# A change to a kernel

A Trainium2 kernel in raw Bass. Each change is traced through the code before it is run; then its result is given, and at the end why.

## The inputs

From the reference program:

~~~python
kernel_name = 'mk_decoder_preln_d1_seqx_r8_791d06'
~~~

The reference program's inputs, by name, type and shape:

~~~text
x: float32 [64, 128, 128]
ctx_1024: float32 [64, 77, 128]
L0_attn_Wq: float32 [128, 1024]
L0_attn_Wk: float32 [128, 1024]
L0_attn_Wv: float32 [128, 1024]
L0_attn_Wo: float32 [1024, 128]
L0_attn_proj: float32 [64, 64]
L0_xattn_ln_l_w: float32 [128]
L0_xattn_ln_l_b: float32 [128]
L0_xattn_ln_c_w: float32 [128]
L0_xattn_ln_c_b: float32 [128]
L0_xattn_Wq: float32 [128, 1024]
L0_xattn_Wkv: float32 [128, 2048]
L0_xattn_Wo: float32 [1024, 128]
L0_xattn_bo: float32 [128]
L0_ffn_weight: float32 [128, 128]
~~~

## The kernel

This version passes the check below. Parts that the changes do not touch are left out, as marked.

~~~python
import concourse.bass as bass
from concourse import mybir
from contextlib import ExitStack
def decoder_layer(nc, x, ctx_in, wq1, wk1, wv1, wo1, proj, lnl_w, lnl_b, lnc_w, lnc_b,
                  wq2, wkv2, wo2, bo2, w_ffn, out):
    F32 = mybir.dt.float32
    F32R = mybir.dt.float32r
    ALU = mybir.AluOpType
    ACT = mybir.ActivationFunctionType
    AX = mybir.AxisListType
    NB, S, D = x.shape
    C = ctx_in.shape[1]
    HD = proj.shape[0]
    NH = wq1.shape[1] // HD
    NP = NH // 2
    GB = 4
    NG = NB // GB
    W = GB * S
# ... lines 19 to 22 left out
    NQ = NH // QH
# ... lines 24 to 30 left out
    with stack:
# ... lines 32 to 38 left out
        causal = sb("causal", [128, 1, S])
# ... lines 40 to 54 left out
        def variance(dve, parts, n, a, b, halves, done, mean, var):
# ... lines 56 to 58 left out
            dve.tensor_tensor(sq_sum[p], st6[p, :, 2], st6[p, :, 5], ALU.add).then_inc(halves, 1)
# ... lines 60 to 62 left out
            dve.scalar_tensor_tensor(sq_dif[p], m_dif[p], a / 4, m_dif[p], ALU.mult, ALU.mult).then_inc(halves, 1)
            dve.wait_ge(halves, 2 * n + 2)
            dve.tensor_tensor(var[p, :, 0], var_part[p], sq_dif[p], ALU.add).then_inc(done, 1)
# ... lines 66 to 80 left out
        def ln_power(pool, n):
            pool.wait_ge(ln_v, n + 1)
            pool.tensor_tensor(r1[:, :, 0], t1[:, :, 0], minus_half[:, 0:GB], ALU.pow).then_inc(ln_r, 1)
# ... lines 84 to 113 left out
        def norm_apply(pool, norm, src, dst, parts, g, ready):
# ... lines 115 to 120 left out
            pool.tensor_tensor(dst[p], dst[p], norm.factor[p].broadcast_to([parts, GB, D]), ALU.mult)\
                .then_inc(ready, 1)
# ... lines 123 to 129 left out
        rawv2 = phase_a.enter_context(nc.sbuf_tensor("rawv2", [D, INNER], F32))
        rawo2 = phase_a.enter_context(nc.sbuf_tensor("rawo2", [128, NP * D], F32))
        ffn_t, ffn_gt, ffn_lt = (phase_a.enter_context(nc.sbuf_tensor(n, [D, D], F32)) for n in
                                 ("ffn_t", "ffn_gt", "ffn_lt"))
        PS = stack.enter_context(nc.psum_tensor("PS", [128, 8, 512], F32))
# ... lines 135 to 144 left out
        split_b = ((w_in["wv2"], rawv2, wv2_hi, wv2_lo), (w_in["wo2"], rawo2, wo2_hi, wo2_lo))
        def high_split(act, matrices):
            for loaded, src, hi, _ in matrices:
                act.wait_ge(loaded, 16)
                act.activation(hi[:], src[:], ACT.Copy).then_inc(s_hi, 1)
        def low_split(dve, matrices, before):
            for i, (_, src, hi, lo) in enumerate(matrices):
                dve.wait_ge(s_hi, before + i + 1)
                dve.tensor_tensor(lo[:], src[:], hi[:].bitcast(F32), ALU.subtract).then_inc(s_lo, 1)
        prep_stack = ExitStack()
        with prep_stack:
# ... lines 156 to 159 left out
            rawo1 = psb("rawo1", [128, NP * D])
# ... lines 161 to 163 left out
            NT = NP // 4
            NM = NH // 4
            T_BANKS = P_BANKS = 4
# ... lines 167 to 169 left out
            for hi, lo in ((wq1_hi, wq1_lo), (wk1_hi, wk1_lo)):
                for c in range(0, NP, 4):
# ... lines 172 to 175 left out
            with nc.Block() as block:
# ... lines 177 to 197 left out
                def _(pool):
                    pool.memset(projbd[:], 0.0).then_inc(zeroed, 1)
                    pool.memset(ident[:], 0.0).then_inc(zeroed, 1)
                    pool.memset(causal[:], 1.0).then_inc(zeroed, 1)
# ... lines 202 to 205 left out
                    pool.affine_select(out=causal[:, 0, :], in_=causal[:, 0, :], compare_op=ALU.is_ge, fill=0.0,
                                       base=0, pattern=[[1, S]], channel_multiplier=-1).then_inc(consts, 1)
                    ln_power(pool, 0)
                @block.tensor
                def _(pe):
                    def transposes(i):
                        pe.wait_ge(raw_in[i], 16)
                        for c in range(NT):
# ... lines 214 to 216 left out
                            for k in range(4):
                                at = (4 * c + k) * 128
                                mm = pe.transpose(PS[:, n % T_BANKS, k * 128:(k + 1) * 128], raw[i][:, at:at + 128],
                                                  ident[:])
                            mm.then_inc(t_mm, 1)
# ... lines 222 to 225 left out
                    def with_proj(i):
                        pe.wait_ge(t_cp, (i + 1) * NT)
                        for c in range(NT):
                            b = product_bank(i * NT + c)
                            for k in range(4):
                                at = (4 * c + k) * 128
                                mm = pe.matmul(b[:, k * 128:(k + 1) * 128], wt[i][:, at:at + 128], projbd[:],
                                               start=True, stop=True)
                            mm.then_inc(p_mm, 1)
# ... lines 235 to 243 left out
                    for n in range(NM):
                        b = product_bank(2 * NT + n)
                        for k in range(4):
                            h = (n // 2) * 8 + n % 2 + 2 * k
                            r, at = HD * (h % 2), (h // 2) * 128
                            mm = pe.matmul(b[:, k * 128:(k + 1) * 128], wt[3][r:r + HD, at:at + 128],
                                           wt[2][r:r + HD, at:at + 128], start=True, stop=True)
                        mm.then_inc(p_mm, 1)
# ... lines 252 to 254 left out
                def _(act):
# ... lines 256 to 259 left out
                    act.dma_start(projbd[0:HD, 0:HD], proj).then_inc(w_in["proj"], 16)
                    act.dma_start(projbd[HD:128, HD:128], proj).then_inc(w_in["proj"], 16)
                    def copy_transposes(i):
                        for c in range(NT):
                            n = i * NT + c
                            act.wait_ge(t_mm, n + 1)
                            act.activation(wt[i][:, c * 512:(c + 1) * 512], PS[:, n % T_BANKS, :], ACT.Copy)\
                               .then_inc(t_cp, 1)
                    def high_parts(ns):
                        for n in ns:
                            act.wait_ge(p_mm, n + 1)
                            act.activation(dests[n][0], PS[:, T_BANKS + n % P_BANKS, :], ACT.Copy).then_inc(p_hi, 1)
# ... lines 272 to 274 left out
                    high_split(act, split_a)
# ... lines 276 to 279 left out
                    act.activation(ffn_t[:], PS[:, 0, 0:D], ACT.Copy).then_inc(t_cp, 1)
                @block.vector
                def _(dve):
                    def low_parts(ns):
                        for n in ns:
                            hi, lo = dests[n]
                            dve.wait_ge(p_hi, n + 1)
                            dve.tensor_tensor(lo, PS[:, T_BANKS + n % P_BANKS, :], hi.bitcast(F32), ALU.subtract)\
                               .then_inc(p_lo, 1)
                    low_parts(range(2 * NT))
                    dve.wait_ge(x_in[0], 16)
                    ln_factor(dve, 0, 0)
                    low_split(dve, split_a, 0)
                    ln_apply(dve, 0, 0)
                    low_parts(range(2 * NT, len(dests)))
        with ExitStack() as pa:
            def asb(name, shape, dt=F32):
                return pa.enter_context(nc.sbuf_tensor(name, shape, dt))
            def asem(name):
                return pa.enter_context(nc.semaphore(name))
# ... lines 300 to 308 stand in the diff
            on = asb("a_on", [128, 2, GB, 2, HD])
            ot_hi, ot_lo = asb("a_ot_hi", [128, W], F32R), asb("a_ot_lo", [128, W], F32R)
            acc_sb = asb("a_acc_sb", [D, W])
            B_QK, B_MISC, B_A, B_O, B_OT, B_ACC = 0, 1, 2, 4, 6, 7
            q_proj, k_proj = asem("q_proj"), asem("k_proj")
# ... lines 314 to 319 stand in the diff
            ot_done, wo_done = asem("ot_done"), asem("wo_done")
            othi_done, otlo_done = asem("othi_done"), asem("otlo_done")
            v_mm = asem("v_mm")
            misc_free = asem("misc_free")
            acc_evac, fin_done = asem("acc_evac"), asem("fin_done")
            xt_done, xthi_done, cur_ready = asem("xt_done"), asem("xthi_done"), asem("cur_ready")
            ones_set = asem("ones_set")
            N_PRO = 1 + GB
            def use(g, first, p, kind):
                i = p + (1 if p > 3 else 0)
                if kind == "xt":
                    i = 4
                if not first and (p > 1 or kind == "fin"):
                    i += 1
                return (N_PRO if first else 10 * g + 4) + (i if not (kind == "fin") else 2)
            def split3(pe, dst, w_hi, w_lo, x_hi, x_lo, start=True, stop=True):
                pe.matmul(dst, w_hi, x_hi, start=start, stop=False)
                pe.matmul(dst, w_hi, x_lo, start=False, stop=False)
                return pe.matmul(dst, w_lo, x_hi, start=False, stop=stop)
            def v_bank(b, i):
                return B_A + b if i is None else B_MISC
            def v_args(b, half, hi, lo):
                s, c = slice(b * S, (b + 1) * S), slice(half * HALF, (half + 1) * HALF)
                return hi[:, s], lo[:, s], wv1_hi[:, c], wv1_lo[:, c]
            with nc.Block() as block:
# ... lines 345 to 349 left out
                def _(pe):
                    def xt_transposes(g, i):
                        pe.wait_ge(xn_ready, g + 1)
                        if not (isinstance(i, int) and i == 0):
                            pe.wait_ge(misc_free, i)
                        for b in range(GB):
                            mm = pe.transpose(PS[:, B_MISC, b * S:(b + 1) * S], xn[:, b, :], ident[:])
                        mm.then_inc(xt_done, 1)
                    def v_half(b, half, hi, lo, i):
                        if i is not None:
                            pe.wait_ge(misc_free, i)
                        split3(pe, PS[:, v_bank(b, i), :], *v_args(b, half, hi, lo)).then_inc(v_mm, 1)
                    def proj_step(p, w_hi, w_lo, hi, lo, done):
                        c = slice(p * 128, (p + 1) * 128)
                        split3(pe, PS[:, B_QK, :], w_hi[:, c], w_lo[:, c], hi[:], lo[:]).then_inc(done, 1)
                    def wo_step(p):
                        split3(pe, PS[:, B_ACC, :], wo1_hi[:, p * D:(p + 1) * D], wo1_lo[:, p * D:(p + 1) * D], ot_hi[:], ot_lo[:],
                               start=(p == 0), stop=(p == NP - 1)).then_inc(wo_done, 1)
                    def fin_transposes(i, n):
                        pe.wait_ge(acc_evac, n)
                        pe.wait_ge(misc_free, i)
                        for b in range(GB):
                            mm = pe.transpose(PS[:, B_MISC, b * S:(b + 1) * S], acc_sb[:, b * S:(b + 1) * S], ident[:])
                        mm.then_inc(fin_done, 1)
                    def ot_transposes(p):
                        for b in range(GB):
                            mm = pe.transpose(PS[:, B_OT, b * S:(b + 1) * S],
                                              on[:, p % 2, b, :, :].rearrange("s h d -> s (h d)"), ident[:])
                        mm.then_inc(ot_done, 1)
                    def group(g, first, last):
                        for p in range(NP):
                            u = NP * g + p
                            begin = first and p == 0
# ... lines 383 to 417 stand in the diff
                            if p == 0:
# ... lines 419 to 439 stand in the diff
                    v_half(0, 0, xtn_hi, xtn_lo, None)
                    v_half(1, 0, xtn_hi, xtn_lo, None)
                    pe.wait_ge(fq_done, 1)
                    proj_step(0, wk1_hi, wk1_lo, xtn_hi, xtn_lo, k_proj)
                    v_half(2, 0, xtn_hi, xtn_lo, None)
                    v_half(3, 0, xtn_hi, xtn_lo, None)
                    group(0, True, False)
                    with pe.Fori(1, NG - 1) as g:
# ... lines 448 to 455 stand in the diff
                    fin_transposes(use(NG - 1, False, 3, "v") + 1, NG)
                @block.scalar
                def _(act):
                    def exp_step(u1, mm, e, read, negative, done):
                        act.wait_ge(mm, u1)
                        if read is not None:
                            act.wait_ge(*read)
                        act.activation(e[:], PS[:, B_QK, :], ACT.Relu, scale=-1.0).then_inc(negative, 1)
                        act.wait_ge(negative, u1)
                        act.activation(e[:], e[:], ACT.Exp, scale=-1.0).then_inc(done, 1)
                    def v_evac(b, half, n, bank=B_MISC):
                        act.wait_ge(v_mm, n)
                        act.activation(v[:, b, half * NP:(half + 1) * NP, 0:HD],
                                       PS[:, bank, :].rearrange("s (h d) -> s h d", d=HD),
                                       ACT.Copy).then_inc(misc_free, 1)
                    def ot_hi_step(n):
                        act.wait_ge(ot_done, n)
                        act.activation(ot_hi[:], PS[:, B_OT, :], ACT.Copy).then_inc(othi_done, 1)
                    def xt_hi_evac(n):
                        act.wait_ge(xt_done, n)
                        act.activation(xtn_hi[:], PS[:, B_MISC, :], ACT.Copy).then_inc(xthi_done, 1)
                    def copy_over():
                        act.activation(xt_hi[:], xtn_hi[:].bitcast(F32), ACT.Copy)
                        act.activation(xt_lo[:], xtn_lo[:].bitcast(F32), ACT.Copy).then_inc(cur_ready, 1)
# ... lines 480 to 497 stand in the diff
                                v_evac(p, 1, u + GB + 1)
# ... lines 499 to 516 stand in the diff
                    act.wait_ge(misc_free, 1)
                    copy_over()
                    v_evac(2, 0, 3, v_bank(2, None))
                    v_evac(3, 0, 4, v_bank(3, None))
                    group(0, True, False)
                    with act.Fori(1, NG - 1) as g:
                        group(g, False, False)
                    group(NG - 1, False, True)
                    act.wait_ge(wo_done, NP * NG - 1)
                    ot_hi_step(NP * NG)
                    acc_to_sbuf(NG)
# ... lines 528 to 547 stand in the diff
                        dve.tensor_scalar(den[:, :, :, 0], o[:, :, :, HD], EPS_DEN, None, ALU.add).then_inc(den_done, 1)
                        dve.wait_ge(den_done, n)
                        dve.reciprocal(rden[:], den[:]).then_inc(rden_done, 1)
                        dve.wait_ge(rden_done, n)
                        if wait_ot is not None:
                            dve.wait_ge(ot_done, wait_ot)
                        dve.tensor_tensor(on[:, p % 2].rearrange("s b h d -> s h b d"), o[:, :, :, 0:HD],
                                          rden[:].broadcast_to([128, 2, GB, HD]), ALU.mult).then_inc(norm_done, 1)
                    def ot_lo_step(n):
                        dve.wait_ge(othi_done, n)
                        dve.tensor_tensor(ot_lo[:], PS[:, B_OT, :], ot_hi[:].bitcast(F32), ALU.subtract)\
                           .then_inc(otlo_done, 1)
                    def xt_lo_evac(n):
                        dve.wait_ge(xthi_done, n)
                        dve.tensor_tensor(xtn_lo[:], PS[:, B_MISC, :], xtn_hi[:].bitcast(F32), ALU.subtract)\
                           .then_inc(misc_free, 1)
                    def residual(g, n):
                        dve.wait_ge(fin_done, n)
                        xs = X[:, bass.ts(g, GB), :]
                        dve.tensor_tensor(xs, PS[:, B_MISC, :].rearrange("s (b d) -> s b d", d=D), xs, ALU.add)\
                           .then_inc(misc_free, 1)
                    def signs():
                        dve.wait_ge(t_cp, 4 * NP // 4 + 1)
                        dve.tensor_scalar(ffn_gt[:], ffn_t[:], 0.0, None, ALU.is_gt).then_inc(sign_gt, 1)
                        dve.tensor_scalar(ffn_lt[:], ffn_t[:], 0.0, None, ALU.is_lt).then_inc(sign_lt, 1)
                        dve.wait_ge(sign_gt, 1)
                        dve.wait_ge(sign_lt, 1)
                        dve.tensor_tensor(sign_t[:], ffn_gt[:], ffn_lt[:], ALU.subtract).then_inc(sign_done, 1)
                    def group(g, first, last):
                        for p in range(NP):
                            u = NP * g + p
# ... lines 579 to 622 stand in the diff
        with ExitStack() as pb:
            def bsb(name, shape, dt=F32):
                return pb.enter_context(nc.sbuf_tensor(name, shape, dt))
            def bsem(name):
                return pb.enter_context(nc.semaphore(name))
            cy = bsb("b_cy", [D, GC])
            ct_hi, ct_lo = bsb("b_ct_hi", [D, GC], F32R), bsb("b_ct_lo", [D, GC], F32R)
            ctn_hi, ctn_lo = bsb("b_ctn_hi", [D, GC], F32R), bsb("b_ctn_lo", [D, GC], F32R)
            lat_t = bsb("b_lat_t", [D, W])
            lat_hi, lat_lo = bsb("b_lat_hi", [D, W], F32R), bsb("b_lat_lo", [D, W], F32R)
            g_hi = bsb("b_g_hi", [D, 2, GB, QC], F32R)
            g_lo = bsb("b_g_lo", [D, 2, GB, QC], F32R)
# ... lines 635 to 637 left out
            pt = bsb("b_pt", [C, GB, QH, S])
            v2 = bsb("b_v2", [C, GB, NH, HD])
            ot2_hi, ot2_lo = bsb("b_ot_hi", [128, 2, W], F32R), bsb("b_ot_lo", [128, 2, W], F32R)
            acc2_sb = bsb("b_acc_sb", [D, W])
            fn = bsb("b_fn", [128, GB, D])
            ft_hi, ft_lo = bsb("b_ft_hi", [D, W], F32R), bsb("b_ft_lo", [D, W], F32R)
            P_ACC, P_G, P_S, P_PT, P_MISC = 0, 1, 3, 5, 7
# ... lines 645 to 667 left out
            with nc.Block() as block:
                @block.sync
                def _(sp):
# ... lines 671 to 674 left out
                    with sp.Fori(0, NG - 2) as g:
# ... lines 676 to 680 left out
                def _(pool):
# ... lines 682 to 687 left out
                    def divide(u, q):
                        rows = e[:, q % 2].rearrange("s b (h c) -> s (b h) c", c=C)
                        pool.wait_ge(inverted, u + 1)
                        pool.tensor_tensor(rows, rows, rsum[:].broadcast_to([128, GB * QH, C]), ALU.mult)\
                            .then_inc(p_ready, 1)
                    def group(g, first, last):
                        for q in range(NQ):
                            if q == 1 and not last:
                                apply_ctx(g + 1)
                            if q == 2 and not last:
                                apply_lat(g + 1)
                            if q == 3 and not first:
                                norm_power(pool, norm_ffn, g - 1)
                            divide(NQ * g + q, q)
                    group(0, True, False)
                    with pool.Fori(1, NG - 1) as g:
                        group(g, False, False)
                    group(NG - 1, False, True)
                    norm_power(pool, norm_ffn, NG - 1)
                @block.tensor
                def _(pe):
# ... lines 709 to 718 left out
                    def v_step(b, half, hi, lo, i):
                        if i is not None:
                            pe.wait_ge(misc2, i)
                        s, c = slice(b * C, (b + 1) * C), slice(half * HALF, (half + 1) * HALF)
                        three(PS[0:C, P_VB if i is None else P_MISC, :], hi[:, s], lo[:, s], wv2_hi[:, c], wv2_lo[:, c]).then_inc(v2_mm, 1)
                    def four_transposes(bank, src, done):
                        for b in range(GB):
                            mm = pe.transpose(PS[:, bank, b * S:(b + 1) * S], src(b), ident[:])
                        mm.then_inc(done, 1)
                    def ct_transposes(n, i):
# ... lines 729 to 731 left out
                        for b in range(GB):
                            mm = pe.transpose(PS[:, P_MISC, b * C:(b + 1) * C], cn[:, b, :], ident[0:C, 0:C])
                        mm.then_inc(ct_mm, 1)
# ... lines 735 to 737 left out
                    def fin_transposes(n):
                        pe.wait_ge(acc2_ev, n)
                        four_transposes(P_TB, lambda b: acc2_sb[:, b * S:(b + 1) * S], fin2_mm)
# ... lines 741 to 744 left out
                    def ffn(i_ft, i):
                        pe.wait_ge(misc2, i_ft + 1)
                        pe.wait_ge(misc2, i)
                        for b in range(GB):
                            s = slice(b * S, (b + 1) * S)
                            pe.matmul(PS[:, P_MISC, s], ft_hi[:, s], sign_t[:], start=True, stop=False)
                            mm = pe.matmul(PS[:, P_MISC, s], ft_lo[:, s], sign_t[:], start=False, stop=True)
                        mm.then_inc(ff_mm, 1)
                    def wo_step(q, n):
                        for pp in range(2):
                            pe.wait_ge(ot_ev, 2 * (n - 1) + pp + 1)
                            k = 2 * q + pp
                            mm = three(PS[:, P_ACC, :], wo2_hi[:, k * D:(k + 1) * D], wo2_lo[:, k * D:(k + 1) * D], ot2_hi[:, pp, :],
                                       ot2_lo[:, pp, :], start=(k == 0), stop=(k == NP - 1))
                        mm.then_inc(wo_mm, 1)
                    def scores(q, u, bs, begin):
                        pe.wait_ge(g_ev, QH * (u + 1))
                        for b in bs:
                            if b < 2 and not begin:
                                pe.wait_ge(ot_ev, 2 * (u - 2) + b + 1)
                            elif b >= 2 or not (isinstance(u, int) and u == 0):
                                pe.wait_ge(s_ev, GB * u + b - 1)
                            s = slice(b * S, (b + 1) * S)
                            three(PS[:, P_S + b % 2, 0:QC], lat_hi[:, s], lat_lo[:, s], g_hi[:, q % 2, b, :],
                                  g_lo[:, q % 2, b, :]).then_inc(s_mm, 1)
                    def pt_part(q, v, bs, begin):
                        pe.wait_ge(p_ready, v + 1)
                        for b in bs:
                            if not (begin and b < 2):
                                pe.wait_ge(pt_ev, GB * v + b - 1)
                            for i in range(QH):
                                mm = pe.transpose(PS[0:C, P_PT + b % 2, i * S:(i + 1) * S],
                                                  e[:, q % 2, b, i * C:(i + 1) * C], ident[:])
                            mm.then_inc(pt_mm, 1)
                    def pv_part(q, v, bs):
                        pe.wait_ge(pt_ev, GB * v + bs[-1] + 1)
                        for pp in range(2):
                            for b in bs:
                                for i in range(2):
                                    mm = pe.matmul(PS[i * HD:(i + 1) * HD, P_S + pp, b * S:(b + 1) * S],
                                                   v2[:, b, QH * q + 2 * pp + i, :], pt[:, b, 2 * pp + i, :],
                                                   start=True, stop=True)
                            if bs[-1] == GB - 1:
                                mm.then_inc(pv_mm, 1)
                    def group(g, first, last):
                        for q in range(NQ):
                            u = NQ * g + q
                            more = not (last and q == NQ - 1)
# ... lines 793 to 813 left out
                            def v_turn(i):
                                use = at(f"v{q}") if i == q // 3 else None
# ... lines 816 to 860 left out
                    U = NQ * NG
# ... lines 862 to 869 left out
                def _(act):
                    def copy(dst, src, done):
                        act.activation(dst, src, ACT.Copy).then_inc(done, 1)
# ... lines 873 to 883 left out
                    def copy_over():
                        act.activation(ct_hi[:], ctn_hi[:].bitcast(F32), ACT.Copy)
                        copy(ct_lo[:], ctn_lo[:].bitcast(F32), ct_cur)
# ... lines 887 to 917 left out
                    def group(g, first, last):
# ... lines 919 to 986 left out
                def _(dve):
# ... lines 988 to 993 left out
                    def ct_lo_step(n):
                        dve.wait_ge(cthi_done, n)
                        dve.tensor_tensor(ctn_lo[:], cy[:], ctn_hi[:].bitcast(F32), ALU.subtract).then_inc(ctn_ready, 1)
# ... lines 997 to 1000 left out
                    def g_lo_part(q, base, heads):
                        for i in heads:
                            dve.wait_ge(ghi_done, base + i + 1)
                            c = slice(i * C, (i + 1) * C)
                            dve.tensor_tensor(g_lo[:, q % 2, :, c],
                                              PS[:, P_G + i % 2, 0:GC].rearrange("p (b c) -> p b c", c=C),
                                              g_hi[:, q % 2, :, c].bitcast(F32), ALU.subtract).then_inc(g_ev, 1)
                    def ot_lo_step(v):
                        for pp in range(2):
                            dve.wait_ge(othi2, 2 * v + pp + 1)
                            dve.tensor_tensor(ot2_lo[:, pp, :], PS[:, P_S + pp, :], ot2_hi[:, pp, :].bitcast(F32),
                                              ALU.subtract).then_inc(ot_ev, 1)
# ... lines 1013 to 1023 left out
                    def residual(g, n):
                        dve.wait_ge(fin2_mm, n)
                        xs = X[:, bass.ts(g, GB), :]
                        dve.tensor_tensor(xs, PS[:, P_TB, :].rearrange("s (b d) -> s b d", d=D), xs, ALU.add)\
                           .then_inc(res_done, 1)
# ... lines 1029 to 1037 left out
                    def group(g, first, last):
                        for q in range(NQ):
                            u = NQ * g + q
                            n = 2 if first else 3 * g + 1
                            more = not (last and q == NQ - 1)
                            if q == 0:
                                lat_lo_step(g + 1)
                            if q == 2 and not first:
                                residual(g - 1, g)
                            if more:
                                g_lo_part((q + 1) % NQ, QH * (u + 1), (0, 1))
                            if q == 0 and not last:
                                factor_ctx(dve, g + 1, n)
                            if q == 1 and not last:
                                factor_lat(dve, g + 1, n + 1)
                            if q == 2 and not first:
                                dve.wait_ge(res_done, g)
                                dve.memset(sums[:, 0:1], 0.0)
                                factor_ffn(dve, g - 1, n if last else n + 2)
                            if q == 3 and not first:
                                apply_ffn(g - 1)
                            if more:
                                g_lo_part((q + 1) % NQ, QH * (u + 1), (2, 3))
                            if q == 3 and not first:
                                ft_lo_step(g)
                            exp_sums(u, q)
                            if q == 2 and not last:
                                ct_lo_step(g + 2)
                            if q == 3 and not first:
                                last_residual(g - 1, g)
                            if not (first and q == 0):
                                ot_lo_step(u - 1)
# ... lines 1070 to 1101 left out
~~~

## The check

Each version is built for the chip and then run in the instruction-level simulator with its race detector on. The run must end, and the outputs must be finite and agree with the reference within bounds. A version can fail by a data race, a semaphore race, a deadlock, NaN or inf, wrong values, a read of memory that it has not written, or a refusal by the build. The simulator fills memory that was never written with NaN and refuses most reads of bytes that still belong to an earlier tile. The race detector takes semaphore waits and drains, with what follows from them, as order. Queue order serves between TensorE's matmuls and transposes, except in the row-tile case below; on another engine it does not order a compute instruction's write after an earlier compute instruction's read, whatever the distance. It also counts as data races, when nothing orders them, two engines on one PSUM bank and 32-partition quadrant, reads included; two matmuls from different row tiles of one tiling mode into one bank and quadrant; and two Pool instructions in which different Q7 cores both read or both write the same 16 partitions, the cores being counted from each operand's start partition. A wait on an engine's compute instruction covers its earlier compute instructions. Most reads of SBUF or PSUM bytes last written under another tensor's name are refused, padding included.

## Change 1, to the kernel above

~~~diff
--- before.py
+++ after.py
@@ -300,9 +300,10 @@
             xt_hi, xt_lo = asb("a_xt_hi", [D, W], F32R), asb("a_xt_lo", [D, W], F32R)
             xtn_hi, xtn_lo = asb("a_xtn_hi", [D, W], F32R), asb("a_xtn_lo", [D, W], F32R)
             e_q, e_k = asb("a_e_q", [128, W]), asb("a_e_k", [128, W])
-            fq = asb("a_fq", [128, 2, W])
-            fk = asb("a_fk", [128, 2, W])
-            am = asb("a_am", [128, 2, 2, GB, S])
+            fq, fk = asb("a_fq", [128, W]), asb("a_fk", [128, W])
+            fq_hi, fq_lo = asb("a_fq_hi", [128, GB, 2, S], F32R), asb("a_fq_lo", [128, GB, 2, S], F32R)
+            fk_hi, fk_lo = asb("a_fk_hi", [128, W], F32R), asb("a_fk_lo", [128, W], F32R)
+            am = asb("a_am", [128, GB, 2, S])
             v = asb("a_v", [128, GB, NH, HD + 1])
             den = asb("a_den", [128, 2, GB, 1])
             rden = asb("a_rden", [128, 2, GB, 1])
@@ -314,6 +315,8 @@
             nq_done, nk_done = asem("nq_done"), asem("nk_done")
             eq_done, ek_done = asem("eq_done"), asem("ek_done")
             fq_done, fk_done = asem("fq_done"), asem("fk_done")
+            fqhi_done, fqlo_done = asem("fqhi_done"), asem("fqlo_done")
+            fkhi_done, fklo_done = asem("fkhi_done"), asem("fklo_done")
             a_done, mask_done = asem("a_done"), asem("mask_done")
             av_done, norm_done = asem("av_done"), asem("norm_done")
             den_done, rden_done = asem("den_done"), asem("rden_done")
@@ -383,35 +386,42 @@
                             more = not (last and p == NP - 1)
                             nxt = (p + 1) % NP
                             hi, lo = (xtn_hi, xtn_lo) if p == NP - 1 else (xt_hi, xt_lo)
+                            if p == 0:
+                                pe.wait_ge(cur_ready, g + 1)
+                            if p < GB:
+                                v_half(p, 1, xt_hi, xt_lo, use(g, first, p, "v"))
+                            elif not last:
+                                v_half(p - GB, 0, xtn_hi, xtn_lo, use(g, first, p, "v"))
                             if more:
-                                if p == 0:
-                                    pe.wait_ge(cur_ready, g + 1)
                                 if p == NP - 1:
                                     pe.wait_ge(misc_free, use(g, first, 3, "xt") + 1)
                                 pe.wait_ge(fk_done, u + 1)
                                 proj_step(nxt, wq1_hi, wq1_lo, hi, lo, q_proj)
-                            pe.wait_ge(fq_done, u + 1)
-                            pe.wait_ge(fk_done, u + 1)
+                            if not (first and p < 2):
+                                pe.wait_ge(otlo_done, u - 1)
+                                if p == 2 and not first:
+                                    pe.wait_ge(acc_evac, g)
+                                wo_step((p - 2) % NP)
+                            if p == 3 and not last:
+                                xt_transposes(g + 1, use(g, first, 3, "xt"))
+                            pe.wait_ge(fqlo_done, 2 * u + 2)
+                            pe.wait_ge(fklo_done, u + 1)
                             if begin:
                                 pe.wait_ge(misc_free, N_PRO)
                             else:
                                 pe.wait_ge(mask_done, 2 * u)
                             for b in range(GB):
-                                for h in range(2):
-                                    r = slice(h * HD, (h + 1) * HD)
-                                    c = slice(b * S, (b + 1) * S)
-                                    mm = pe.matmul(PS[:, B_A + h, c], fk[r, p % 2, c], fq[r, p % 2, c],
-                                                   start=True, stop=True)
-                            mm.then_inc(a_done, 1)
-                            if p < GB:
-                                v_half(p, 1, xt_hi, xt_lo, use(g, first, p, "v"))
-                            elif not last:
-                                v_half(p - GB, 0, xtn_hi, xtn_lo, use(g, first, p, "v"))
+                                c = slice(b * S, (b + 1) * S)
+                                mm = split3(pe, PS[:, B_A + b // 2, (b % 2) * 2 * S:(b % 2 + 1) * 2 * S],
+                                            fk_hi[:, c], fk_lo[:, c], fq_hi[:, b].rearrange("p h s -> p (h s)"),
+                                            fq_lo[:, b].rearrange("p h s -> p (h s)"))
+                                if b % 2 == 1:
+                                    mm.then_inc(a_done, 1)
                             if not begin:
                                 pe.wait_ge(norm_done, u)
-                                if not (first and p == 1):
-                                    pe.wait_ge(otlo_done, u - 1)
                                 ot_transposes((p - 1) % NP)
+                            if p == 1 and not first:
+                                fin_transposes(use(g, first, 1, "fin"), g)
                             if more:
                                 pe.wait_ge(fq_done, u + 2)
                                 proj_step(nxt, wk1_hi, wk1_lo, hi, lo, k_proj)
@@ -419,21 +429,13 @@
                                 pe.wait_ge(misc_free, use(g, first, 0, "v"))
                             if p == GB:
                                 pe.wait_ge(misc_free, use(g, first, 3, "v") + 1)
-                            for h in range(2):
-                                pe.wait_ge(mask_done, 2 * u + 1 + h)
-                                for b in range(GB):
+                            for b in range(GB):
+                                if b % 2 == 0:
+                                    pe.wait_ge(mask_done, 2 * u + 1 + b // 2)
+                                for h in range(2):
                                     mm = pe.matmul(PS[:, B_O + h, b * (HD + 1):(b + 1) * (HD + 1)],
-                                                   am[:, p % 2, h, b, :], v[:, b, 2 * p + h, :], start=True, stop=True)
+                                                   am[:, b, h, :], v[:, b, 2 * p + h, :], start=True, stop=True)
                             mm.then_inc(av_done, 1)
-                            if not begin:
-                                pe.wait_ge(otlo_done, u)
-                                if p == 1 and not first:
-                                    pe.wait_ge(acc_evac, g)
-                                wo_step((p - 1) % NP)
-                            if p == 1 and not first:
-                                fin_transposes(use(g, first, 1, "fin"), g)
-                            if p == 3 and not last:
-                                xt_transposes(g + 1, use(g, first, 3, "xt"))
                     xt_transposes(0, 0)
                     pe.wait_ge(misc_free, 1)
                     proj_step(0, wq1_hi, wq1_lo, xtn_hi, xtn_lo, q_proj)
@@ -448,8 +450,9 @@
                         group(g, False, False)
                     group(NG - 1, False, True)
                     U = NP * NG
+                    pe.wait_ge(otlo_done, U - 1)
+                    wo_step(NP - 2)
                     pe.wait_ge(norm_done, U)
-                    pe.wait_ge(otlo_done, U - 1)
                     ot_transposes(NP - 1)
                     pe.wait_ge(otlo_done, U)
                     wo_step(NP - 1)
@@ -480,18 +483,23 @@
                     def acc_to_sbuf(n):
                         act.wait_ge(wo_done, NP * n)
                         act.activation(acc_sb[:], PS[:, B_ACC, :], ACT.Copy).then_inc(acc_evac, 1)
+                    def fq_hi_step(u):
+                        act.wait_ge(fq_done, u + 1)
+                        for h in range(2):
+                            r = slice(h * HD, (h + 1) * HD)
+                            act.activation(fq_hi[r, :, h, :], fq[r].rearrange("p (b s) -> p b s", s=S), ACT.Copy)\
+                               .then_inc(fqhi_done, 1)
+                    def fk_hi_step(u):
+                        act.wait_ge(fk_done, u + 1)
+                        act.activation(fk_hi[:], fk[:], ACT.Copy).then_inc(fkhi_done, 1)
                     def group(g, first, last):
                         for p in range(NP):
                             u = NP * g + p
                             begin = first and p == 0
                             more = not (last and p == NP - 1)
-                            if p == 1 and not first:
-                                acc_to_sbuf(g)
-                            if more:
-                                exp_step(u + 2, q_proj, e_q, (fq_done, u + 1), nq_done, eq_done)
-                            if p == NP - 1 and not last:
-                                act.wait_ge(misc_free, use(g, first, 3, "xt") + 1)
-                                copy_over()
+                            if not begin:
+                                act.wait_ge(a_done, 2 * u)
+                            fk_hi_step(u)
                             if p < GB:
                                 if not first:
                                     act.wait_ge(av_done, NP * g)
@@ -499,18 +507,29 @@
                             elif not last:
                                 act.wait_ge(av_done, u - p + NP // 2)
                                 v_evac(p - GB, 0, u + GB + 1)
+                            if more:
+                                exp_step(u + 2, q_proj, e_q, (fq_done, u + 1), nq_done, eq_done)
+                            if p == 1 and not first:
+                                acc_to_sbuf(g)
+                            if p == 3 and not last:
+                                xt_hi_evac(g + 2)
+                            if p == NP - 1 and not last:
+                                act.wait_ge(misc_free, use(g, first, 3, "xt") + 1)
+                                copy_over()
+                            if more:
+                                act.wait_ge(a_done, 2 * u + 2)
+                                fq_hi_step(u + 1)
+                                exp_step(u + 2, k_proj, e_k, (fk_done, u + 1), nk_done, ek_done)
+                            if first and p in (5, 6):
+                                high_split(act, split_b[p - 5:p - 4])
                             if not begin:
                                 if not (first and p == 1):
                                     act.wait_ge(wo_done, u - 1)
                                 ot_hi_step(u)
-                            if more:
-                                exp_step(u + 2, k_proj, e_k, (fk_done, u + 1), nk_done, ek_done)
-                            if p == 3 and not last:
-                                xt_hi_evac(g + 2)
-                            if first and p in (5, 6):
-                                high_split(act, split_b[p - 5:p - 4])
                     xt_hi_evac(1)
                     exp_step(1, q_proj, e_q, None, nq_done, eq_done)
+                    act.wait_ge(ones_set, 3)
+                    fq_hi_step(0)
                     v_evac(0, 0, 1, v_bank(0, None))
                     v_evac(1, 0, 2, v_bank(1, None))
                     exp_step(1, k_proj, e_k, None, nk_done, ek_done)
@@ -528,20 +547,42 @@
                 @block.gpsimd
                 def _(pool):
                     pool.memset(v[:, :, :, HD:HD + 1], 1.0).then_inc(ones_set, 1)
-                    with pool.Fori(1, NG) as g:
-                        ln_power(pool, g)
+                    pool.memset(fq_hi[:], 0.0).then_inc(ones_set, 1)
+                    pool.memset(fq_lo[:], 0.0).then_inc(ones_set, 1)
+                    pool.wait_ge(ones_set, 3)
+                    def fq_lo_step(u):
+                        for h in range(2):
+                            r = slice(h * HD, (h + 1) * HD)
+                            pool.wait_ge(fqhi_done, 2 * u + h + 1)
+                            pool.tensor_tensor(fq_lo[r, :, h, :], fq[r].rearrange("p (b s) -> p b s", s=S),
+                                               fq_hi[r, :, h, :].bitcast(F32), ALU.subtract).then_inc(fqlo_done, 1)
+                    def group(g, last):
+                        for p in range(NP):
+                            if not (last and p == NP - 1):
+                                fq_lo_step(NP * g + p + 1)
+                            if p == 0 and not last:
+                                ln_power(pool, g + 1)
+                    fq_lo_step(0)
+                    group(0, False)
+                    with pool.Fori(1, NG - 1) as g:
+                        group(g, False)
+                    group(NG - 1, True)
                     norm_apply(pool, norm_ctx, CX[:, 0:GB, :], cn, C, 0, cn_ready)
                     norm_apply(pool, norm_lat, X[:, 0:GB, :], ln_x, 128, 0, lnx_ready)
                 @block.vector
                 def _(dve):
-                    def feature(u1, par, e, ready, f, done):
+                    def feature(u1, e, ready, f, done):
                         dve.wait_ge(ready, u1)
-                        dve.scalar_tensor_tensor(f[:, par, :], PS[:, B_QK, :], 0.0, e[:], ALU.max, ALU.add)\
+                        dve.scalar_tensor_tensor(f[:], PS[:, B_QK, :], 0.0, e[:], ALU.max, ALU.add)\
                            .then_inc(done, 1)
-                    def mask(p, h, n):
-                        dve.wait_ge(a_done, n)
-                        dve.tensor_tensor(am[:, p % 2, h], PS[:, B_A + h, :].rearrange("k (b s) -> k b s", s=S),
-                                          causal[:].broadcast_to([128, GB, S]), ALU.mult).then_inc(mask_done, 1)
+                    def fk_lo_step(u):
+                        dve.wait_ge(fkhi_done, u + 1)
+                        dve.tensor_tensor(fk_lo[:], fk[:], fk_hi[:].bitcast(F32), ALU.subtract).then_inc(fklo_done, 1)
+                    def mask(j, u):
+                        dve.wait_ge(a_done, 2 * u + j + 1)
+                        dve.tensor_tensor(am[:, 2 * j:2 * j + 2].rearrange("k b h s -> k (b h) s"),
+                                          PS[:, B_A + j, :].rearrange("k (c s) -> k c s", s=S),
+                                          causal[:].broadcast_to([128, 4, S]), ALU.mult).then_inc(mask_done, 1)
                     def normalise(p, n, wait_ot):
                         dve.wait_ge(av_done, n)
                         o = PS[:, B_O:B_O + 2, 0:GB * (HD + 1)].rearrange("s h (b e) -> s h b e", e=HD + 1)
@@ -579,44 +620,47 @@
                             begin = first and p == 0
                             more = not (last and p == NP - 1)
                             if not (first and p < 2):
-                                dve.wait_ge(av_done, u - 1)
-                            if p == 4 and not last:
-                                xt_lo_evac(g + 2)
-                            if p == 2 and not first:
-                                residual(g - 1, g)
+                                ot_lo_step(u - 1)
+                            fk_lo_step(u)
+                            if not begin:
+                                normalise((p - 1) % NP, u, None if first and p < 3 else u - 2)
                             if more:
-                                feature(u + 2, (p + 1) % 2, e_q, eq_done, fq, fq_done)
-                            mask(p, 0, u + 1)
-                            mask(p, 1, u + 1)
-                            if not begin:
-                                ot_lo_step(u)
-                            if more:
-                                feature(u + 2, (p + 1) % 2, e_k, ek_done, fk, fk_done)
-                            normalise(p, u + 1, None if first and p < 2 else u - 1)
+                                dve.wait_ge(fqlo_done, 2 * u + 2)
+                                feature(u + 2, e_q, eq_done, fq, fq_done)
+                            mask(0, u)
+                            mask(1, u)
                             if p == 0 and not last:
                                 if first:
                                     dve.wait_ge(x_in[1], 16)
                                 ln_factor(dve, g + 1, g + 1)
-                            if p == 1 and not last:
+                            if p == 1 and not first:
+                                residual(g - 1, g)
+                            if p == 2 and not last:
                                 ln_apply(dve, g + 1, g + 1)
-                            if first and p in (5, 6):
-                                low_split(dve, split_b[p - 5:p - 4], 2 + p - 5)
-                            if first and p == 7:
-                                signs()
+                            if p == 3 and not last:
+                                xt_lo_evac(g + 2)
                             if last and p == 1:
                                 dve.wait_ge(ctx_loaded, 16)
                                 factor_ctx(dve, 0, 0)
                             if last and p == 3:
                                 factor_lat(dve, 0, 1)
+                            if more:
+                                feature(u + 2, e_k, ek_done, fk, fk_done)
+                            if first and p in (6, 7):
+                                low_split(dve, split_b[p - 6:p - 5], 2 + p - 6)
+                            if first and p == 5:
+                                signs()
                     xt_lo_evac(1)
                     dve.wait_ge(ones_set, 1)
-                    feature(1, 0, e_q, eq_done, fq, fq_done)
-                    feature(1, 0, e_k, ek_done, fk, fk_done)
+                    feature(1, e_q, eq_done, fq, fq_done)
+                    feature(1, e_k, ek_done, fk, fk_done)
                     group(0, True, False)
                     dve.wait_ge(x_in[2], 16)
                     with dve.Fori(1, NG - 1) as g:
                         group(g, False, False)
                     group(NG - 1, False, True)
+                    ot_lo_step(NP * NG - 1)
+                    normalise(NP - 1, NP * NG, NP * NG - 2)
                     ot_lo_step(NP * NG)
                     residual(NG - 1, NG)
         phase_a.close()
~~~

### Trace

1. The diff in order.
 - Allocations: `fq`, `fk` become single `[128, W]`. New `fq_hi/lo` `[128, GB, 2, S]` and `fk_hi/lo` `[128, W]` in F32R. `am` becomes a single `[128, GB, 2, S]`.
 - Semaphores: `fqhi_done`, `fqlo_done`, `fkhi_done`, `fklo_done`.
 - PE group: v halves move first, `wo_step` lags by two, scores become `split3` into banks 2 and 3 by `b // 2`, and xt, fin and AV are reordered. The tail gains `wo_step(NP - 2)`.
 - ACT: `fq_hi_step`, `fk_hi_step` and a reordered group.
 - Pool: two F32R memsets, `fq_lo_step` on partition halves, and `ln_power` inside the group.
 - DVE: `fk_lo_step`, a new `mask`, `normalise` delayed by one step, moved extras and a new tail.

2. Space, with W=512: `fq`, `fk` and `am` took 4096+4096+8192 = 16384 bytes per partition. Now it is 4096 + 8192 + 4096 + 4096 = 20480. The growth is 4 KiB and the total cannot be formed.

3. Score layout. `fk_hi[:, c]` is K=128 by 128, and the right side is 2S=256 columns (h s). Rows outside a head are zero from `pool.memset(fq_hi[:], 0.0)` and the `fq_lo` memset, so head h gets only its own 64 rows. b=0,1 fill bank 2 and b=2,3 fill bank 3. A second `start` clears bits of a finished group only, and the columns are disjoint. `mask(j)` reads bank 2+j as (c s) with c = 2·(b%2)+h, which matches `am[:, 2j:2j+2]`.

4. Is single `fq` overwritten early? DVE has `dve.wait_ge(fqlo_done, 2 * u + 2)` before `feature(u + 2, e_q...)`. Pool's u-th pair waited `fqhi_done`, so ACT and Pool reads are both finished. `fk`: `feature` waits `ek_done` u+2, which follows `k_proj` u+2. PE issues that after `pe.wait_ge(fklo_done, u + 1)`, so DVE's own read of `fk` is ordered as well.

5. `fq_hi` against the scores: ACT waits `a_done` 2u+2 before `fq_hi_step(u + 1)`, and two increments per u make that the last score. At u=0 the value is 2. `fk_hi_step(u)` waits `a_done` 2u, and `fk_done` u+1 covers DVE's earlier `fk_lo_step`. The lo parts follow the hi parts.

6. `am` has one copy now. `normalise((p - 1) % NP, u, ...)` waits `av_done` u before `mask(0, u)`, so AV of u-1 has read it. `on` alternates: at u=3 the wait is `ot_done` 1, the reader of the same half. The tail passes U-2, again the right one. `rden` is safe because `av_done` u comes after PE's wait on `norm_done` u-1.

7. B_OT and the output product. At u PE waits `otlo_done` u-1, does `wo_step` of u-2, then transposes u-1, so the earlier bank contents have been read. ACT's `ot_hi_step(u)` waits `wo_done` u-1. `wo_step(0)` at p=2 waits `acc_evac` g. In the tail, otlo U-1, wo 6, norm U, transpose, otlo U, wo 7 agrees with `wo_done >= NP * NG - 1` on ACT.

8. MISC bank counts. First group: v 5,6,7,8, xt 9, then 10..13. A middle g: 10g+4, +5, fin +6, +7, +8, xt +9, +10..+13. The last: five uses, then fin at 10g+9. PE's new order keeps this sequence.

9. Could the new order deadlock? At u PE needs `fk_hi` (ACT's first act), `fk_lo` (DVE after `ot_lo_step(u - 1)`, whose ACT half ended u-1) and `fqlo` 2u+2. `q_proj` u+2 is issued before the scores, so `exp_step` and `feature` can run. ACT then waits for scores PE already has inputs for. At p=3 xt comes before the scores, with `xn_ready` from DVE's p=2, `misc_free` from ACT's v_evac. No printed cycle appears. Whether `factor_ctx` waits on Pool stands in lines left out.

10. ScalarE and VectorE operands are legal: halves start at 64 in every operand. Pool touches no PSUM. `memset` and Pool `tensor_tensor` with an F32R output are new forms; the Trainium skill does not say whether either is refused.

11. Startup on Pool. `memset(fq_lo)` runs over 128 partitions, so core 4 writes 64..79. `fq_lo_step` with h=1 starts its operands at partition 64, so by the check's counting core 0 handles 64..79. `pool.wait_ge(ones_set, 3)` stands between, so this pair is ordered. ACT waits the same 3 before writing `fq_hi`, and `dve.wait_ge(ones_set, 1)` is met by the first memset.

12. Which other full-width Pool instruction meets the shifted ones? The group issues `fq_lo_step(NP * g + p + 1)` and, at p=0, `ln_power(pool, g + 1)` right behind it. `ln_power` reads `t1[:, :, 0]` and writes `r1` over 128 partitions: cores 4..7 on 64..127. The h=1 `tensor_tensor` reads `fq` and writes `fq_lo` on 64..127 with cores 0..3. Different cores therefore both read and both write the same 16-partition blocks.

13. Does a wait order that pair? `ln_power`'s only wait is `pool.wait_ge(ln_v, n + 1)`. At g=0, u=0, DVE raises `ln_v` in `ln_factor(dve, 1, 1)`, after `dve.wait_ge(fqlo_done, 2)`. That covers `fq_lo_step(0)` (increments 1 and 2). `fq_lo_step(1)` gives 3 and 4, and DVE waits for 4 only at u=1. So nothing between h=1 of step 1 and `ln_power` waits for completion. The Trainium skill's GPSIMD page states that consecutive Pool instructions are no barrier between the Q7 cores, so queue position does not help. The tensors' bytes are distinct, but the check counts the 16 partitions, reads included.

14. The same form repeats at p=0 of every group but the last. At the end, `norm_apply(... 128 ...)` follows `fq_lo_step(U - 1)` with no printed wait on `fqlo_done`. The old Pool stream held only full-width operands there.

15. Weighing: the data flow, counts and banks close. The F32R memset is an open legality question. The Pool pair of steps 12 and 13 is unordered on every schedule and meets the check's partition rule at the first group, unless that rule requires shared bytes. The forecast is a data race report between `fq_lo_step` h=1 and `ln_power`.

Verdict before the run: it fails with a data race (chance of passing: 40 in 100).

### Result

The version was refused by the build.

~~~text
AssertionError: memset: ap has dtype dt.float32r, which MEMSET cannot write (the compiler back end fails NEFF generation with NCC_IXCG864, an ISA check); memset a float32 bitcast of the access pattern instead, ap.bitcast(dt.float32), which fills it with the constant's float32 bits (a float32r matmul truncates the low 12 mantissa bits of whatever the tile holds)
  line 1143, in kernel: decoder_layer(nc, *args)
  line 547, in decoder_layer: @block.gpsimd
  line 550, in _: pool.memset(fq_hi[:], 0.0).then_inc(ones_set, 1)
~~~

## Trying a fix

The message names `pool.memset(fq_hi[:], 0.0)` at line 550: its output access pattern has dtype float32r, and MEMSET cannot write that. Lines 1143 and 547 are only the call and the `@block.gpsimd` block around it. The change allocates `fq_hi` and `fq_lo` as F32R and clears both on Pool, so the next line, `pool.memset(fq_lo[:], 0.0)`, has the same slip and would be refused once the first is mended. The other printed memsets stood in the version that passed. The zeros are needed, because the half copies leave the other head's 64 rows unwritten and `split3` reads all 128. A repair can write the same bytes through a float32 view. With the matmuls as written, which take the tiles without a bitcast, the allocations stay F32R, so the bitcast belongs on the two memset operands; zero has the same bits in both types.

~~~diff
--- before.py
+++ after.py
@@ -548,6 +548,6 @@
                 def _(pool):
                     pool.memset(v[:, :, :, HD:HD + 1], 1.0).then_inc(ones_set, 1)
-                    pool.memset(fq_hi[:], 0.0).then_inc(ones_set, 1)
-                    pool.memset(fq_lo[:], 0.0).then_inc(ones_set, 1)
+                    pool.memset(fq_hi[:].bitcast(F32), 0.0).then_inc(ones_set, 1)
+                    pool.memset(fq_lo[:].bitcast(F32), 0.0).then_inc(ones_set, 1)
                     pool.wait_ge(ones_set, 3)
                     def fq_lo_step(u):
~~~

Both memsets now write float32 views of the same tensors, so the named refusal goes, and no count or space total moves. Two questions remain that the refusal hid: whether Pool's `tensor_tensor` may write F32R, and the pair of steps 12 and 13, where `fq_lo_step` with h=1 and `ln_power` have different cores on partitions 64 to 127 with no wait between them. The second is the likelier failure, so a pass is less likely than not. Chance of passing: 30 in 100.

The patched version failed with a data race.

~~~text
RaceCondition: Serialization hazard (Pool instruction with Q7 core 0 reading SBUF partitions 64-79 then Pool instruction with Q7 core 4 reading SBUF partitions 64-79): the earlier instruction is Pool instruction #19 and engine Pool is only synchronized with Pool instructions through #17 when the current instruction issues; two Q7 cores both reading, or both writing, the same 16 SBUF partitions at the same time can corrupt data and hang the Pool engine (seen on trn2 hardware). Make the Pool engine wait for the earlier instruction's completion before it issues the current one.
Earlier instruction:
I-2180 :  PL TensorTensor wait:S[fqhi_done]>=4 out=[dt.float32r@a_fq_lo_set+65664:[[1024, 64], [256, 4], [1, 128]]] in=[dt.float32@a_fq_set+32768:[[512, 64], [1, 512]], dt.float32@a_fq_hi_set+65664:[[1024, 64], [256, 4], [1, 128]]] op=AluOpType.subtract  update:S[fqlo_done]++1
Current instruction:
[cut]
~~~

### A second try, on top of the first

The first refusal is gone and the fault it hid, that of steps 12 and 13, now shows. `wait:S[fqhi_done]>=4` marks the earlier instruction #19 as `fq_lo_step(1)` with h=1, whose core 0 serves 64-79. The current one is cut; core 4 there fits the full-width `ln_power(pool, 1)`. Its `ln_v` wait follows DVE's wait for `fqlo_done` 2, hence step 0 and "through #17". The change put `ln_power` among shifted instructions. The repair needs completion waits on both sides: `fqlo_done` 2u+4 before `ln_power`, and `ln_r` g+2 after it, since the next h=1 meets the same cores. `ln_power(pool, 0)` gave `ln_r` its 1. The tail needs `fqlo_done` 2·NP·NG before the `norm_apply` calls. Waits at these joints keep the half-width subtraction whole.

~~~diff
--- before.py
+++ after.py
@@ -562,5 +562,7 @@
                                 fq_lo_step(NP * g + p + 1)
                             if p == 0 and not last:
+                                pool.wait_ge(fqlo_done, 2 * (NP * g + p) + 4)
                                 ln_power(pool, g + 1)
+                                pool.wait_ge(ln_r, g + 2)
                     fq_lo_step(0)
                     group(0, False)
@@ -568,4 +570,5 @@
                         group(g, False)
                     group(NG - 1, True)
+                    pool.wait_ge(fqlo_done, 2 * NP * NG)
                     norm_apply(pool, norm_ctx, CX[:, 0:GB, :], cn, C, 0, cn_ready)
                     norm_apply(pool, norm_lat, X[:, 0:GB, :], ln_x, 128, 0, lnx_ready)
~~~

The three patched joints between full-width and shifted Pool instructions now wait for completion. Each wait is for increments of Pool instructions already issued, so it adds no dependence on another engine beyond theirs and should close no cycle. The halves of one step use cores 0 to 3 on separate partitions. The risk left is a third fault later in the run, or a left-out line that also raises `ln_r`; the traced counts close, so a pass is somewhat likelier than not. Chance of passing: 68 in 100.

The patched version passed the check.

The run confirms that float32 views lift the refusal, and that the waits leave no race; the patched version was not run on a chip. The patch cures both faults and gives up Pool overlap at the joints. No run tested its three waits apart. The try's "the next h=1 meets the same cores" is false: it puts cores 0 to 3 where `ln_power` has 4 to 7. The wait on `ln_r` could also stand between the halves, inside `fq_lo_step`; the wait before `ln_power` could not. The waits inside `norm_apply`, in lines 115 to 120, are left out, so the printed code does not show whether the last joint needed its own.

## Why change 1 failed

The rule that decides the build is in the refusal: MEMSET cannot write a float32r access pattern, and a float32 bitcast is filled instead. The printed memsets before change 1 do not show this form; `v`, for one, takes the `F32` default of `asb`. The patch is a cure there, since the same bytes receive 0.0, which is zero under either dtype.

The second fault has its own rule, from the check and the race message: two Pool instructions in which different Q7 cores both read or both write the same 16 partitions need a wait for completion or an explicit drain between them, whether or not their bytes meet. Before the change, the loop of `ln_power` calls was full width from partition 0, so each core kept its own partitions. The patch orders both sides of `ln_power` and the last subtraction before `norm_apply`.

On a chip. The build refuses this version, so no program exists and nothing reaches a chip.

On a chip. The build refuses this version, so no program exists and nothing reaches a chip.

The trace in hindsight. Step 10 went wrong. It met the right place, "`memset` and Pool `tensor_tensor` with an F32R output", and left it open, and step 15 ranked it below a race. A refusal while tracing comes before any simulated access, so it should have been ranked first. The printed code gave a hint: every printed write to an `F32R` tile of the kernel before the change is an `activation` or a `tensor_tensor`, never a `memset`, and vector reads of the hi tiles go through `.bitcast(F32)`.

Step 10 also coupled the Pool `tensor_tensor` into `fq_lo` with the memset. That form stands in the patched version, which passed.

Steps 12 and 13 hold: with the refusal lifted, the first try's run stopped on a Pool pair that fits theirs. It also settles the doubt in step 15, since that pair shares partitions and the report did not need shared bytes. Inside the groups the trace looked only at `ln_power` after the h=1 half; the next h=1 half after `ln_power` is the same hazard in the other direction. Step 14's "only full-width operands" is loose, since one `norm_apply` covers `C` partitions.

To carry over. When a change adds a memset of a tile, check the dtype of its access pattern: the build refuses a memset through a `float32r` access pattern before any race can be reported, and a memset of its float32 bitcast is one cure. When it also adds Pool instructions that start at another partition, look for waits that order completion on both sides of each neighbour in which a different core reads, or writes, the same 16 partitions.
